# A change to a kernel

A Trainium2 kernel in raw Bass. Each change is traced through the code before it is run; then its result is given, and at the end why.

## The inputs

The reference program's inputs, by name, type and shape:

~~~text
x: float32 [64, 64, 256]
ctx_2048: float32 [64, 64, 256]
L0_ffn_w_r: float32 [256]
L0_ffn_b_r: float32 []
L0_ffn_w1: float32 [256, 1024]
L0_ffn_b1: float32 [1024]
L0_ffn_w2: float32 [1024, 256]
L0_ffn_b2: float32 [256]
L1_xattn_Wi: float32 [768, 16]
L1_xattn_bi: float32 [16]
L1_xattn_Wf: float32 [768, 16]
L1_xattn_bf: float32 [16]
L1_xattn_ln_scale: float32 [256]
L1_ffn_w1: float32 [1024, 256]
L1_ffn_b1: float32 [1024]
L1_ffn_ln_g: float32 [1024]
L1_ffn_ln_b: float32 [1024]
L1_ffn_w2: float32 [256, 1024]
L1_ffn_b2: float32 [256]
L2_xattn_Wq: float32 [256, 256]
L2_xattn_bq: float32 [256]
L2_xattn_Wk: float32 [256, 256]
L2_xattn_bk: float32 [256]
L2_xattn_Wv: float32 [256, 256]
L2_xattn_bv: float32 [256]
L2_xattn_Wo: float32 [256, 256]
L2_xattn_bo: float32 [256]
L2_ffn_w_gate: float32 [1024, 256]
L2_ffn_w_up: float32 [1024, 256]
L2_ffn_w_down: float32 [256, 1024]
L3_xattn_decay: float32 []
L3_xattn_W_in: float32 [256, 256]
L3_xattn_b_in: float32 [256]
L3_xattn_W_out: float32 [256, 256]
L3_xattn_b_out: float32 [256]
L3_xattn_gamma: float32 [256]
L3_xattn_beta: float32 [256]
L3_ffn_kernel: float32 [256, 256]
L3_ffn_bias: float32 [256]
~~~

## The kernel

This version passes the check below. Parts that the changes do not touch are left out, as marked.

~~~python
from contextlib import ExitStack
import numpy as np
import concourse.bass as bass
from concourse import mybir
ALU = mybir.AluOpType
ACT = mybir.ActivationFunctionType
AX = mybir.AxisListType
F32 = mybir.dt.float32
BF16 = mybir.dt.bfloat16
P = 128
B, L, D = 64, 64, 256
N = B * L
# ... lines 13 to 20 left out
KEEP = L // 2
LN_EPS = 1e-5
MAGIC = 12582912.0
BIG = 1.0e30
class Scope:
    def __init__(self, nc, ctx, name):
        self.nc, self.ctx, self.name, self.sems = nc, ctx, name, []
        ctx.callback(self.close)
    def sb(self, name, shape, dt=F32):
        return self.ctx.enter_context(self.nc.sbuf_tensor(f"{self.name}_{name}", shape, dt))
    def ps(self, name, shape, dt=F32):
        return self.ctx.enter_context(self.nc.psum_tensor(f"{self.name}_{name}", shape, dt))
    def sem(self, name):
        self.sems.append(self.nc.alloc_semaphore(name=f"{self.name}_{name}"))
        return self.sems[-1]
    def close(self):
        if self.sems:
            self.nc.clear_and_free_semaphores(self.sems)
            self.nc.all_engine_barrier()
class Steps:
    def __init__(self, engine, done, per, i=0):
        self.engine, self.done, self.per, self.i, self.n = engine, done, per, i, 0
    def __call__(self, instruction):
        self.n += 1
        instruction.then_inc(self.done, 1)
        self.engine.wait_ge(self.done, self.i * self.per + self.n)
    def end(self):
        assert self.n == self.per, (self.n, self.per)
def held(engine, value):
    return value if isinstance(value, int) else engine.snap(value)
def spread(ap, dim, n):
    return ap.unsqueeze(dim).to_broadcast(list(ap.shape[:dim]) + [n] + list(ap.shape[dim:]))
def first_attention(nc, io, X, CT, ident, identb, zq, ck, o_dram, r_dram, ST, wsum):
    R = 9 * DH0
    RM = R + 3
    LAG = 3
    BUFS = 4
    UNITS = 2 * T
    PAIRS = T // 2
    GROUP_IN = 16 * 4
    SCALE = float(DH0) ** -0.5
    RING = (0, 1, 2, 0, 1, 2, 1, 2)
    VALUES_AT = {(3, 1): (0, 0), (1, 1): (1, 1)}
    LEAD = 12
    WEIGHTS = 9
    with ExitStack() as ctx:
        s = Scope(nc, ctx, "ratt")
        Q9 = s.sb("Q9", [P, BUFS, NH0, 2, D], BF16)
        K9 = s.sb("K9", [P, BUFS, NH0, 2, D], BF16)
        E = s.sb("E", [P, 4, 4, KC, D])
        V9 = s.sb("V9", [P, 2, KC, NH0, 32])
        nmax = s.sb("nmax", [P, 2, NH0, 2])
        rest = s.sb("rest", [P, 2, NH0, 2])
        zero = s.sb("zero", [P, NH0, 2])
        parts = s.sb("parts", [P, 2, P], BF16)
        rows = s.sb("rows", [2 * 3 * NH0, 2, P], BF16)
        ones = s.sb("ones", [3, D], BF16)
        O = s.sb("O", [P, 2, 4, 2, D])
        num = s.sb("num", [P, 2, 2, D])
        den = s.sb("den", [P, 2, 2, D])
        inv = s.sb("inv", [P, 2, L])
        C = s.sb("C", [P, 2, 2, D])
        Z = s.sb("Z", [P, 2, D])
        CS = s.sb("CS", [P, 3, 2, D], BF16)
        ZS = s.sb("ZS", [P, 3, 2, D], BF16)
        product = s.sb("product", [P, KC, 4, L])
        stats, mv = s.sb("stats", [P, 2, 6]), s.sb("mv", [P, 2, 2])
        veps, rstd, shift = s.sb("veps", [P, 2]), s.sb("rstd", [P, 2]), s.sb("shift", [P, 2, 2])
        eps, mhalf, none = s.sb("eps", [P, 2]), s.sb("mhalf", [P, 2]), s.sb("none", [P, 2])
        decay, keep = s.sb("decay", [P, 1]), s.sb("keep", [P, 3])
        one, powers, flip = s.sb("one", [P, P]), s.sb("powers", [P, L]), s.sb("flip", [P, L])
        factors, flipped, col = s.sb("factors", [P, L]), s.sb("flipped", [P, L]), s.sb("col", [P, 1])
        wdiag, wrow = flipped, factors
        psS = s.ps("psS", [P, 3, 512])
        psT = s.ps("psT", [P, 2, 2, KC, D])
        psO = s.ps("psO", [P, 2, D])
        psM = psS[:, 0, 0:P // 2].bitcast(BF16)
        ready, v_set, ident_set, expd, w_steps, w_spread = (
            s.sem(x) for x in ("ready", "v_set", "ident_set", "expd", "w_steps", "w_spread"))
        decay_in, ones_set, ones_in = s.sem("decay_in"), s.sem("ones_set"), s.sem("ones_in")
# ... lines 101 to 110 stand in the diff
            s.sem(x) for x in ("scores", "maxed", "pool_step", "split", "turned", "row_out"))
        row_in = [s.sem(f"row_in{b}") for b in range(2)]
        to_dram = [s.sem(f"to_dram{b}") for b in range(2)]
        d_in = [s.sem(f"d_in{b}") for b in range(2)]
        r_out = [s.sem(f"r_out{b}") for b in range(2)]
        o_back = [s.sem(f"o_back{b}") for b in range(2)]
        written, exped, v_in, pv, o_out = (s.sem(x) for x in ("written", "exped", "v_in", "pv", "o_out"))
        inverted, scaled, added = s.sem("inverted"), s.sem("scaled"), s.sem("added")
        x_dram = io["x"].rearrange("(t u) l d -> t (u l) d", u=2)
        c_dram = io["ctx_2048"].rearrange("(t u) l d -> t (u l) d", u=2)
        def is_unit(n):
            return 0 <= n < UNITS
        def is_pair(a):
            return 0 <= a < PAIRS
        def at(n, r):
            a, left = divmod(n + LEAD - r, 4)
            return a if left == 0 and is_pair(a) else None
        job, jobs = {}, 0
        for n in range(-LEAD, UNITS + LAG + 1):
            for p in range(4):
                if is_unit(n - LAG):
                    job["shift", n - LAG, p] = jobs
                    jobs += 1
                if p == 1 and at(n, 1) is not None:
                    job["turn", at(n, 1)] = jobs
                    jobs += 1
        with nc.Block() as block:
            @block.sync
            def _(sp):
                def load_x(a):
                    if a > 1:
                        sp.wait_ge(x_in[a % 2], a // 2 * 16)
                    sp.dma_start(X[:, 2 * a:2 * a + 2, :],
                                 x_dram[2 * a:2 * a + 2].rearrange("t p d -> p t d")).then_inc(x_in[a % 2], 16)
                def load_c(a):
                    if a > 1:
                        sp.wait_ge(c_third, a - 1)
                    sp.dma_start(C[:, a % 2],
                                 c_dram[2 * a:2 * a + 2].rearrange("t p d -> p t d")).then_inc(c_in[a % 2], 16)
# ... lines 150 to 163 stand in the diff
                    sp.dma_start(Q9[0:R, g % BUFS].rearrange("p h u m -> p (h u m)"), spread(q, 1, 3)).then_inc(
# ... lines 165 to 171 stand in the diff
                                     k).then_inc(group_in[g % BUFS], 16)
                def bring_row(n):
                    u, buf = n % 2, n // 2 % BUFS
                    sp.wait_ge(row_out, n + 1)
                    for c in range(2):
                        sp.dma_start(Q9[R:RM, buf, :, u, c * P:(c + 1) * P],
                                     rows[c * 3 * NH0:(c + 1) * 3 * NH0, u, :]).then_inc(row_in[u], 16)
                def out(a):
                    sp.wait_ge(o_out, a * 4 + 4)
                    for g in range(4):
                        to = o_dram.rearrange("a (w g) c m -> a g c w m", g=4)[a, g]
                        sp.dma_start(to, O[32 * g:32 * g + DH0 + 1, a % 2].rearrange(
                            "p w u m -> p w (u m)")).then_inc(to_dram[a % 2], 16)
                def sums_back(a):
                    sp.wait_ge(to_dram[a % 2], a // 2 * 64 + 64)
                    sp.dma_start(inv[:, a % 2], o_dram[a][:, DH0, :].rearrange(
                        "w (k m) -> w k m", k=8)).then_inc(d_in[a % 2], 16)
                def inverses_out(a):
                    sp.wait_ge(inverted, a + 1)
                    sp.dma_start(r_dram.rearrange("a w (k m) -> (a w k) m", k=8)[a * P:(a + 1) * P],
                                 inv[:, a % 2]).then_inc(r_out[a % 2], 16)
                def back(a):
                    sp.wait_ge(r_out[a % 2], a // 2 * 16 + 16)
                    sp.dma_start(den[:, a % 2].rearrange("p u m -> p (u m)"), spread(r_dram[a], 1, DH0)).then_inc(
                        o_back[a % 2], 16)
                    sp.dma_start(num[:, a % 2].rearrange("p u m -> p (u m)"), o_dram[a][:, 0:DH0, :]).then_inc(
                        o_back[a % 2], 16)
                sp.dma_start(decay[:], spread(io["L3_xattn_decay"], 0, P)).then_inc(decay_in, 16)
                for n in range(-LEAD - 3, UNITS + 11):
                    if at(n, -3) is not None:
                        load_x(at(n, -3))
                        load_c(at(n, -3))
                    if is_unit(n - 1):
                        bring_row(n - 1)
                    if n % 2 and is_unit(n + 3):
                        load_q((n + 3) // 2)
                    if n % 2 == 0 and is_unit(n + 2):
                        load_k((n + 2) // 2)
                    c = n // 4 - 2
                    if n % 4 == 0:
                        if is_pair(c - 1):
                            inverses_out(c - 1)
                        if is_pair(c):
                            out(c)
                    if n % 4 == 1 and is_pair(c):
                        sums_back(c)
                    if n % 4 == 2 and is_pair(c - 1):
                        back(c - 1)
                    for part in range(3):
                        if at(n, 3 + part) is not None:
                            store_c(at(n, 3 + part), part)
                        if at(n, 6 + part) is not None:
                            store_z(at(n, 6 + part), part)
                    if n == -LEAD + 1:
                        sp.wait_ge(ones_set, 1)
                        for buf in range(BUFS):
                            sp.dma_start(K9[R:RM, buf].rearrange("p h u m -> p (h u) m"),
                                         spread(ones[:], 1, 2 * NH0)).then_inc(ones_in, 16)
            @block.gpsimd
            def _(pool):
                gp = nc.gpsimd
                gp.memset(mhalf[:], -0.5).then_inc(ready, 1)
                gp.memset(eps[:], LN_EPS).then_inc(ready, 1)
                gp.memset(none[:], 0.0).then_inc(ready, 1)
                gp.memset(ident[:], 0.0).then_inc(ready, 1)
                pool.wait_ge(ready, 4)
                gp.affine_select(out=ident[:], in_=ident[:], compare_op=ALU.not_equal, fill=1.0, base=0,
                                 pattern=[[-1, P]], channel_multiplier=1).then_inc(ready, 1)
                gp.memset(one[:], 1.0).then_inc(ready, 1)
                gp.memset(flip[:], 0.0).then_inc(ready, 1)
                gp.memset(ones[:], 1.0).then_inc(ones_set, 1)
                pool.wait_ge(ready, 7)
                for n in range(2):
                    gp.affine_select(out=flip[:], in_=flip[:], compare_op=ALU.not_equal, fill=1.0,
                                     base=1 - L - n * L, pattern=[[1, L]], channel_multiplier=1).then_inc(ready, 1)
                    pool.wait_ge(ready, 8 + n)
                gp.memset(zero[:], 0.0).then_inc(v_set, 1)
                gp.memset(parts[:], 0.0).then_inc(v_set, 1)
                gp.memset(V9[:], 0.0).then_inc(v_set, 1)
                pool.wait_ge(v_set, 3)
                gp.memset(V9[:, :, :, :, DH0:DH0 + 1], 1.0).then_inc(v_set, 1)
                pool.wait_ge(v_set, 4)
                def root(a):
                    pool.wait_ge(z_agg, a * 2 + 2)
                    gp.tensor_tensor(veps[:], mv[:, :, 1], eps[:], ALU.add).then_inc(z_pool, 1)
                    pool.wait_ge(z_pool, a * 3 + 1)
                    if a > 0:
                        pool.wait_ge(z_done, a * 2)
                    gp.tensor_tensor(rstd[:], veps[:], mhalf[:], ALU.pow).then_inc(z_pool, 1)
                    pool.wait_ge(z_pool, a * 3 + 2)
                    gp.tensor_tensor(shift[:, 0], mv[:, :, 0], rstd[:], ALU.mult).then_inc(z_pool, 1)
                    pool.wait_ge(z_pool, a * 3 + 3)
                    gp.tensor_tensor(shift[:, 1], none[:], shift[:, 0], ALU.subtract).then_inc(z_shift, 1)
                def rest_of_z(a):
# ... lines 266 to 274 stand in the diff
                    pool.wait_ge(written, job["turn", a] + 1)
# ... lines 276 to 284 stand in the diff
                    if a == 0:
                        pool.wait_ge(w_steps, WEIGHTS)
                    if a > 0:
                        pool.wait_ge(st_done, a)
                    gp.tensor_tensor(product[:].rearrange("p k b l -> p (k b) l"),
                                     CT[:, :, a * 4 * L:(a + 1) * 4 * L].rearrange("p k (b l) -> p k b l", l=L),
                                     spread(spread(wrow[:], 1, 4), 1, KC), ALU.mult).then_inc(weighed, 1)
                def take(m):
                    batch = m // 4 * 4 + m % 2 * 2 + m % 4 // 2
                    pool.wait_ge(exped, job["turn", m // 4] + 1)
                    if m > 1:
                        pool.wait_ge(pv, m - 1)
                    gp.tensor_copy(
                        V9[:, m % 2, :, :, 0:DH0],
                        CT[:, :, batch * L:batch * L + L].rearrange("p k (h r) -> p k h r", r=DH0)).then_inc(v_in, 1)
                def split_max(n):
                    step = Steps(pool, pool_step, 4, n)
                    pool.wait_ge(maxed, n * NH0 + NH0)
                    if n > 1:
                        pool.wait_ge(turned, n - 1)
                    b = n % 2
                    p = parts[:, b, 0:6 * NH0].rearrange("p (c s h) -> p s h c", s=3, h=NH0)
                    step(gp.tensor_tensor(p[:, 0], nmax[:, b], zero[:], ALU.add))
                    step(gp.tensor_tensor(rest[:, 0], nmax[:, b], p[:, 0], ALU.subtract))
                    step(gp.tensor_tensor(p[:, 1], rest[:, 0], zero[:], ALU.add))
                    step(gp.tensor_tensor(rest[:, 1], rest[:, 0], p[:, 1], ALU.subtract))
                    gp.tensor_tensor(p[:, 2], rest[:, 1], zero[:], ALU.add).then_inc(split, 1)
                    step.end()
                def scale_and_add(a):
                    pool.wait_ge(o_back[a % 2], a // 2 * 32 + 32)
                    gp.tensor_tensor(num[:, a % 2], num[:, a % 2], den[:, a % 2], ALU.mult).then_inc(scaled, 1)
                    pool.wait_ge(scaled, a + 1)
                    to = X[:, 2 * a:2 * a + 2, :]
                    gp.tensor_tensor(to, to, num[:, a % 2], ALU.add).then_inc(added, 1)
                for n in range(-LEAD, UNITS + 14):
                    if is_unit(n - LAG):
                        take(n - LAG)
                    if is_unit(n - 1):
                        split_max(n - 1)
# ... lines 324 to 332 stand in the diff
                        weigh(at(n, 4))
                    if at(n, 6) is not None:
                        rest_of_z(at(n, 6))
                    if at(n, 7) is not None:
                        third_of_z(at(n, 7))
            @block.tensor
            def _(pe):
                def score(n, h):
                    buf = n // 2 % BUFS
                    if h == 0 and n % 2 == 0:
                        pe.wait_ge(group_in[buf], n // 8 * GROUP_IN + GROUP_IN)
                    if h == 0 and n > 1:
                        pe.wait_ge(row_out, n - 1)
                    if h in (1, 2) and n > 0:
                        pe.wait_ge(maxed, n * NH0 + (h - 2))
                    if h > 2:
                        pe.wait_ge(maxed, n * NH0 + (h - 2 if h < 6 else h - 1))
                    for c in range(2):
                        mm = nc.tensor.matmul(psS[:, RING[h], c * D:(c + 1) * D],
                                              Q9[0:R, buf, h, n % 2, c * P:(c + 1) * P], K9[0:R, buf, h, n % 2, :],
                                              start=True, stop=True)
                    mm.then_inc(scores, 1)
                def turn_max(n):
                    pe.wait_ge(split, n + 1)
                    if is_unit(n + 1):
                        pe.wait_ge(maxed, (n + 1) * NH0 + 4)
                    nc.tensor.transpose(psM, parts[:, n % 2, :], identb[:]).then_inc(turned, 1)
                def shift_scores(m, p, e):
                    h, u, buf, j = 2 * p + e, m % 2, m // 2 % BUFS, job["shift", m, p]
                    if p == 0 and e == 0:
                        pe.wait_ge(row_in[u], m // 2 * 32 + 32)
                    if e == 0 and j > 1:
                        pe.wait_ge(exped, j - 1)
                    for c in range(KC):
                        mm = nc.tensor.matmul(psT[:, j % 2, e, c, :], K9[0:RM, buf, h, u, c * P:(c + 1) * P],
                                              Q9[0:RM, buf, h, u, :], start=True, stop=True)
                    if e == 1:
                        mm.then_inc(written, 1)
                def turn_context(a):
                    j = job["turn", a]
                    pe.wait_ge(c_in[a % 2], a // 2 * 16 + 16)
                    if j > 1:
                        pe.wait_ge(exped, j - 1)
                    for k in range(KC):
                        for t in range(2):
                            mm = nc.tensor.transpose(psT[:, j % 2, 0, k, t * P:(t + 1) * P],
                                                     C[:, a % 2, t, k * P:(k + 1) * P], ident[:])
                    mm.then_inc(written, 1)
                def values(m, q):
                    if q == 0:
                        pe.wait_ge(v_in, m + 1)
                        if m > 0:
                            pe.wait_ge(o_out, m)
                    pe.wait_ge(exped, job["shift", m, 2 * q + 1] + 1)
                    for c in range(KC):
                        for g in range(4):
                            mm = nc.tensor.matmul(psO[32 * g:32 * g + 32, q, :], V9[:, m % 2, c, q * 4 + g, :],
                                                  E[:, m % 2 * 2 + q, g, c, :], start=(c == 0), stop=(c == KC - 1),
                                                  skip_group_check=True)
                    if q == 1:
                        mm.then_inc(pv, 1)
                pe.wait_ge(ready, 9)
                for n in range(-LEAD, UNITS + LAG + 1):
                    m = n - LAG
                    if n == -LEAD:
                        pe.wait_ge(w_steps, WEIGHTS - 1)
                        nc.tensor.matmul(psS[:, 2, 0:L], one[0:L, :], wdiag[0:L, :], start=True, stop=True).then_inc(
                            w_spread, 1)
                    if n == 0:
                        pe.wait_ge(v_set, 4)
                        pe.wait_ge(ones_in, 16 * BUFS)
                        pe.wait_ge(ident_set, 1)
                        pe.wait_ge(w_steps, WEIGHTS)
                    for p in range(4):
                        for e in range(2):
                            if is_unit(n):
                                score(n, 2 * p + e)
                            if is_unit(m):
                                shift_scores(m, p, e)
                            if (p, e) in VALUES_AT:
                                ago, q = VALUES_AT[p, e]
                                if is_unit(m - ago):
                                    values(m - ago, q)
                        if p == 1 and at(n, 1) is not None:
                            turn_context(at(n, 1))
                        if p == 2 and is_unit(n - 1):
                            turn_max(n - 1)
            @block.scalar
            def _(act):
                sc = nc.scalar
                def row(n):
                    act.wait_ge(turned, n + 1)
                    if n > 1:
                        act.wait_ge(row_in[n % 2], n // 2 * 32)
                    sc.copy(rows[:, n % 2, :], psM[0:6 * NH0]).then_inc(row_out, 1)
                def exp(m, p):
                    j = job["shift", m, p]
                    act.wait_ge(written, j + 1)
                    if p == 0 and m > 1:
                        act.wait_ge(pv, m - 1)
                    sc.activation(E[:, m % 2 * 2 + p // 2, 2 * (p % 2):2 * (p % 2) + 2], psT[:, j % 2], ACT.Exp,
                                  scale=SCALE).then_inc(exped, 1)
                def take_context(a):
                    j = job["turn", a]
                    act.wait_ge(written, j + 1)
                    sc.copy(CT[:, :, a * 2 * P:(a + 1) * 2 * P], psT[:, j % 2, 0]).then_inc(exped, 1)
                def leave(m):
                    a, w = m // 4, m % 4
                    act.wait_ge(pv, m + 1)
                    if w == 0 and a > 1:
                        act.wait_ge(to_dram[a % 2], a // 2 * 64)
                    O_ = O[:, a % 2].rearrange("p (b q) u m -> p b q u m", b=2)
                    sc.copy(O_[:, w // 2, :, w % 2, :], psO[:]).then_inc(o_out, 1)
                def normalise(a):
                    act.wait_ge(z_shift, a + 1)
                    if a > 0:
                        act.wait_ge(z_third, a)
                    for t in range(2):
                        sc.activation(Z[:, t], X[:, 2 * a + t, :], ACT.Identity, bias=shift[:, 1, t:t + 1],
                                      scale=rstd[:, t:t + 1]).then_inc(z_done, 1)
# ... lines 453 to 464 stand in the diff
                for n in range(-LEAD, UNITS + LAG + 1):
                    m = n - LAG
                    for p in range(4):
                        if is_unit(m):
                            exp(m, p)
                        if p == 1 and is_unit(m - 1):
                            leave(m - 1)
                        if p == 1 and at(n, 1) is not None:
                            take_context(at(n, 1))
                        if p == 2 and is_unit(n - 1):
                            row(n - 1)
                    if at(n, 2) is not None:
                        first_of_c(at(n, 2))
                    if at(n, 4) is not None:
                        normalise(at(n, 4))
                    if at(n, 5) is not None:
                        first_of_z(at(n, 5))
            @block.vector
            def _(dve):
                v = nc.vector
                def take_stats(a):
                    dve.wait_ge(x_in[a % 2], a // 2 * 16 + 16)
                    if a > 0:
                        dve.wait_ge(z_agg, a * 2)
                    for t in range(2):
                        v.bn_stats(stats[:, t, :], X[:, 2 * a + t, :]).then_inc(z_stats, 1)
                def aggregate(a):
                    dve.wait_ge(z_stats, a * 2 + 2)
                    if a > 0:
                        dve.wait_ge(z_shift, a)
                    for t in range(2):
                        v.bn_aggr(mv[:, t, :], stats[:, t, :]).then_inc(z_agg, 1)
                def sum_context(a):
                    dve.wait_ge(weighed, a + 1)
                    v.tensor_reduce(ST[:, :, 4 * a:4 * a + 4], product[:], AX.X, ALU.add).then_inc(st_done, 1)
                def maximum(n, h):
                    dve.wait_ge(scores, n * NH0 + (h + 1))
                    v.tensor_reduce(nmax[:, n % 2, h, :], psS[:, RING[h]].rearrange("p (c t) -> p c t", c=2), AX.X,
                                    ALU.max, negate=True).then_inc(maxed, 1)
                def invert(a):
                    dve.wait_ge(d_in[a % 2], a // 2 * 16 + 16)
                    if a > 1:
                        dve.wait_ge(added, a - 1)
                    v.reciprocal(inv[:, a % 2], inv[:, a % 2]).then_inc(inverted, 1)
                def weights():
                    step = Steps(dve, w_steps, WEIGHTS)
                    dve.wait_ge(expd, 1)
                    dve.wait_ge(ready, 9)
                    step(v.tensor_scalar(keep[:, 1:2], keep[:, 0:1], 1.0, None, ALU.add))
                    step(v.reciprocal(keep[:, 2:3], keep[:, 1:2]))
                    step(v.tensor_scalar(factors[:], one[:, 0:L], keep[:, 2:3], None, ALU.mult))
                    step(v.tensor_tensor_scan(powers[:], factors[:], one[:, 0:L], 0.0, ALU.mult, ALU.add))
                    step(v.tensor_reduce(wsum[:], powers[:], AX.X, ALU.add))
                    step(v.tensor_tensor(flipped[:], powers[:], flip[:], ALU.mult))
                    step(v.tensor_reduce(col[:], flipped[:], AX.X, ALU.add))
                    step(v.tensor_scalar(wdiag[:], ident[:, 0:L], col[:, 0:1], None, ALU.mult))
                dve.wait_ge(ready, 9)
                v.tensor_copy(identb[:], ident[:]).then_inc(ident_set, 1)
                weights()
                for n in range(-LEAD, UNITS + 8):
                    if is_unit(n):
                        if n > 1:
                            dve.wait_ge(split, n - 1)
                        for h in range(NH0):
                            maximum(n, h)
                    if n % 4 == 3 and is_pair(n // 4 - 2):
# ... lines 531 to 538 stand in the diff
                        dve.wait_ge(w_spread, 1)
                        v.tensor_copy(wrow[:], psS[:, 2, 0:L]).then_inc(w_steps, 1)
def pipeline(engine, front, back):
    front(0, 0)
    front(1, 1)
    back(0, 0)
    with engine.Fori(0, NG // 2 - 1) as h:
        front(h * 2 + 2, 0)
        back(h * 2 + 1, 1)
        front(h * 2 + 3, 1)
        back(h * 2 + 2, 0)
    back(NG - 1, 1)
def rounds(engine, step, last):
    step(0, 0)
    step(1, 1)
    with engine.Fori(1, NG // 2 - 1) as h:
        step(h * 2, 0)
        step(h * 2 + 1, 1)
    for g in range(NG - 2, last + 1):
        step(g, g % 2)
def every_group(engine, step, last):
    for g in range(last + 1):
        step(g, g % 2)
def is_group(g):
    return not isinstance(g, int) or 0 <= g < NG
def later(g, rounds):
    return not isinstance(g, int) or g >= rounds
class Norm:
    def __init__(self, nc, s, X, eps=LN_EPS):
        self.nc, self.X, self.eps_value = nc, X, eps
        self.stats = s.sb("stats", [P, G, 6])
        self.mv = s.sb("mv", [P, G, 2])
        self.veps = s.sb("veps", [P, G])
        self.rstd = s.sb("rstd", [P, G])
        self.mhalf = s.sb("mhalf", [P, G])
        self.eps = s.sb("eps", [P, G])
        self.set = s.sem("norm_set")
        self.stats_done, self.veps_done = s.sem("stats_done"), s.sem("veps_done")
        self.rstd_done, self.normed = s.sem("rstd_done"), s.sem("normed")
    def constants(self, pool):
        self.nc.gpsimd.memset(self.mhalf[:], -0.5).then_inc(self.set, 1)
        self.nc.gpsimd.memset(self.eps[:], self.eps_value).then_inc(self.set, 1)
        pool.wait_ge(self.set, 2)
    def on_pool(self, pool, g):
        pool.wait_ge(self.stats_done, g * G + G)
        self.nc.gpsimd.tensor_tensor(self.veps[:], self.mv[:, :, 1], self.eps[:], ALU.add).then_inc(self.veps_done, 1)
        pool.wait_ge(self.veps_done, g + 1)
        self.nc.gpsimd.tensor_tensor(self.rstd[:], self.veps[:], self.mhalf[:], ALU.pow).then_inc(self.rstd_done, 1)
    def on_vector(self, dve, g, Z):
        self.take_stats(dve, g)
        self.normalise(dve, g, Z)
    def take_stats(self, dve, g):
        for j in range(G):
            self.nc.vector.bn_stats(self.stats[:, j, :], self.X[:, g * G + j, :])
        dve.drain()
        for j in range(G):
            self.nc.vector.bn_aggr(self.mv[:, j, :], self.stats[:, j, :]).then_inc(self.stats_done, 1)
    def normalise(self, dve, g, Z):
        dve.wait_ge(self.rstd_done, g + 1)
        dve.wait_ge(self.stats_done, g * G + G)
        for j in range(G):
            self.nc.vector.tensor_scalar(Z[:, j, :], self.X[:, g * G + j, :], self.mv[:, j, 0:1],
                                         self.rstd[:, j:j + 1], ALU.subtract, ALU.mult).then_inc(self.normed, 1)
def selected_ffn(nc, io, X, ident):
    FC = FF // P
    SL = 2 * KEEP
    with ExitStack() as ctx:
        s = Scope(nc, ctx, "sffn")
        norm = Norm(nc, s, X)
        W1 = s.sb("W1", [P, KC, FF])
        W2 = s.sb("W2", [P, FC, D])
        b1 = s.sb("b1", [P, FC])
        b2 = s.sb("b2", [P, D])
        wr = s.sb("wr", [P, D])
        br = s.sb("br", [P, 1])
        Z = s.sb("Z", [P, 2, G, D])
        zw = s.sb("zw", [P, D])
        sc = s.sb("sc", [P, 2, G])
        same = s.sb("same", [P, P])
        own = s.sb("own", [P, L])
        before = s.sb("before", [P, L])
# ... lines 620 to 822 left out
class Heads:
# ... lines 824 to 845 left out
    def expand(self, sp, g, keys, free):
        for half in range(2):
            if free[half] is not None:
# ... lines 849 to 905 left out
def gated_attention(nc, io, X, CT, ident, identb, KX, VB, rows_dram):
    NG2 = 2 * NH
    GH = G * NH
    MX_ROW, A_ROW, ROWS = L, L + 3 * HC, L + 3 * HC + 6
    LOW = -3.0e38
    with ExitStack() as ctx:
# ... lines 912 to 928 left out
        pair = s.sb("pair", [GH, 3, P])
# ... lines 930 to 954 left out
        def at(n):
            return n // G, n % G
        with nc.Block() as block:
            @block.sync
            def _(sp):
                with nc.allow_non_contiguous_dma(reason="16 gates for each feature"):
                    for part, W in enumerate((WZ, WC, WV_)):
                        for n, name in enumerate(("Wi", "Wf")):
                            sp.dma_start(W[:, :, n * NH:(n + 1) * NH],
                                         io["L1_xattn_" + name][part * D:(part + 1) * D, :].rearrange(
# ... lines 965 to 1014 left out
            def _(pool):
# ... lines 1016 to 1037 left out
                def split_rows(g):
                    step = Steps(pool, split_steps, 4, g)
                    x = pair[:, 0:2]
# ... lines 1041 to 1055 left out
            def _(dve):
# ... lines 1057 to 1074 left out
                def running_maximum(g):
# ... lines 1076 to 1080 left out
                    step(v.tensor_copy(pair[:, 0], psG[0:GH, 0:P]))
                    for u in range(2):
                        x = pair[:, 0, u * L:(u + 1) * L]
                        step(v.tensor_tensor_scan(pair[:, 2, u * L:(u + 1) * L], x, x, LOW, ALU.max, ALU.max))
                    step(v.tensor_scalar(pair[:, 1], pair[:, 2], -1.0, None, ALU.mult))
# ... lines 1086 to 1190 left out
            def _(pe):
# ... lines 1192 to 1227 left out
                def turn_maximum(g):
                    pe.wait_ge(pair_steps, g * PPER + PPER - 1)
                    nc.tensor.transpose(psG[:, 0:GH], pair[:, 2], ident[0:GH, 0:GH]).then_inc(m_turned, 1)
# ... lines 1231 to 1436 left out
class Rounded:
# ... lines 1438 to 1473 left out
    def on_vector(self, dve, g, w, part):
        v, Z = self.nc.vector, self.Z
        if part == 0:
            self.norm.take_stats(dve, g)
        if part == 1:
            self.norm.normalise(dve, g, Z)
        if part == 2:
# ... lines 1481 to 1493 left out
        if part == 3:
# ... lines 1495 to 1609 left out
def normed_ffn(nc, io, X, ident, identb, bias_dram):
# ... lines 1611 to 1614 left out
    with ExitStack() as ctx:
# ... lines 1616 to 1679 left out
        with nc.Block() as block:
# ... lines 1681 to 1688 left out
            def _(pool):
# ... lines 1690 to 1698 left out
                def root(g):
                    pool.wait_ge(z_stats, g * G + G)
                    gp.tensor_tensor(zveps[:], zmv[:, :, 1], ln_eps[:], ALU.add).then_inc(z_pool, 1)
                    pool.wait_ge(z_pool, g * 4 + 1)
                    gp.tensor_tensor(zrstd[:], zveps[:], mhalf[:], ALU.pow).then_inc(z_rstd, 1)
                    pool.wait_ge(z_rstd, g + 1)
                    gp.tensor_tensor(zu[:, 0], zmv[:, :, 1], zrstd[:], ALU.mult).then_inc(z_pool, 1)
                    pool.wait_ge(z_pool, g * 4 + 2)
                    gp.tensor_tensor(zu[:, 1], zu[:, 0], zrstd[:], ALU.mult).then_inc(z_pool, 1)
                    pool.wait_ge(z_pool, g * 4 + 3)
                    gp.tensor_tensor(zu[:, 2], zu[:, 1], rms_eps[:], ALU.add).then_inc(z_pool, 1)
                    pool.wait_ge(z_pool, g * 4 + 4)
                    gp.tensor_tensor(zr[:], zu[:, 2], mhalf[:], ALU.pow).then_inc(z_r, 1)
# ... lines 1712 to 1736 left out
                root(0)
                split_inverse(0)
                for g in range(NG + 2):
# ... lines 1740 to 1743 left out
                    if is_group(g + 1):
                        root(g + 1)
# ... lines 1746 to 2278 left out
def gated_ffn(nc, io, X, ident, identb, late, ST, wsum, sums):
# ... lines 2280 to 2282 left out
    with ExitStack() as ctx:
# ... lines 2284 to 2291 left out
        S = s.sb("S", [P, 2, HALF])
# ... lines 2293 to 2333 left out
        with nc.Block() as block:
            @block.gpsimd
            def _(pool):
# ... lines 2337 to 2343 left out
                def root(g):
                    pool.wait_ge(z_stats, g * G + G)
                    gp.tensor_tensor(zveps[:], zmv[:, :, 1], ln_eps[:], ALU.add).then_inc(z_pool, 1)
                    pool.wait_ge(z_pool, g * 4 + 1)
                    gp.tensor_tensor(zrstd[:], zveps[:], mhalf[:], ALU.pow).then_inc(z_rstd, 1)
                    pool.wait_ge(z_rstd, g + 1)
                    gp.tensor_tensor(zu[:, 0], zmv[:, :, 1], zrstd[:], ALU.mult).then_inc(z_pool, 1)
                    pool.wait_ge(z_pool, g * 4 + 2)
                    gp.tensor_tensor(zu[:, 1], zu[:, 0], zrstd[:], ALU.mult).then_inc(z_pool, 1)
                    pool.wait_ge(z_pool, g * 4 + 3)
                    gp.tensor_tensor(zu[:, 2], zu[:, 1], rms_eps[:], ALU.add).then_inc(z_pool, 1)
                    pool.wait_ge(z_pool, g * 4 + 4)
                    gp.tensor_tensor(zr[:], zu[:, 2], mhalf[:], ALU.pow).then_inc(z_r, 1)
# ... lines 2357 to 2359 left out
                root(0)
                for g in range(NG + 1):
                    if is_group(g - 1):
                        rms_root(g - 1)
                    if is_group(g + 1):
                        root(g + 1)
# ... lines 2366 to 3110 left out
~~~

## The check

Each version is built for the chip and then run in the instruction-level simulator with its race detector on. The run must end, and the outputs must be finite and agree with the reference within bounds. A version can fail by a data race, a semaphore race, a deadlock, NaN or inf, wrong values, a read of memory that it has not written, or a refusal by the build. The simulator fills memory that was never written with NaN and refuses most reads of bytes that still belong to an earlier tile. The race detector takes semaphore waits and drains, with what follows from them, as order. Queue order serves between TensorE's matmuls and transposes, except in the row-tile case below; on another engine it does not order a compute instruction's write after an earlier compute instruction's read, whatever the distance. It also counts as data races, when nothing orders them, two engines on one PSUM bank and 32-partition quadrant, reads included; two matmuls from different row tiles of one tiling mode into one bank and quadrant; and two Pool instructions in which different Q7 cores both read or both write the same 16 partitions, the cores being counted from each operand's start partition. A wait on an engine's compute instruction covers its earlier compute instructions. Most reads of SBUF or PSUM bytes last written under another tensor's name are refused, padding included.

## Change 1, to the kernel above

~~~diff
--- before.py
+++ after.py
@@ -101,10 +101,10 @@
         x_in = [s.sem(f"x_in{w}") for w in range(2)]
         c_in = [s.sem(f"c_in{w}") for w in range(2)]
         z_stats, z_agg, z_pool, z_shift, z_done = (s.sem(x) for x in ("z_stats", "z_agg", "z_pool", "z_shift", "z_done"))
-        z_first, z_rest, z_second, z_third, z_out = (
-            s.sem(x) for x in ("z_first", "z_rest", "z_second", "z_third", "z_out"))
-        c_first, c_rest, c_second, c_third, c_out = (
-            s.sem(x) for x in ("c_first", "c_rest", "c_second", "c_third", "c_out"))
+        z_first, z_rest, z_second, z_third = (s.sem(x) for x in ("z_first", "z_rest", "z_second", "z_third"))
+        c_first, c_rest, c_second, c_third = (s.sem(x) for x in ("c_first", "c_rest", "c_second", "c_third"))
+        z_out = [s.sem(f"z_out{part}") for part in range(3)]
+        c_out = [s.sem(f"c_out{part}") for part in range(3)]
         weighed, st_done = s.sem("weighed"), s.sem("st_done")
         group_in = [s.sem(f"group_in{n}") for n in range(BUFS)]
         scores, maxed, pool_step, split, turned, row_out = (
@@ -150,14 +150,15 @@
                 def store_c(a, part):
                     sp.wait_ge((c_first, c_second, c_third)[part], a + 1)
                     sp.dma_start(ck.rearrange("r s a h u m -> s a h r (u m)")[part, a],
-                                 CS[:, part].rearrange("p u m -> p (u m)")).then_inc(c_out, 16)
+                                 CS[:, part].rearrange("p u m -> p (u m)")).then_inc(c_out[part], 16)
                 def store_z(a, part):
                     sp.wait_ge((z_first, z_second, z_third)[part], a + 1)
                     sp.dma_start(zq.rearrange("s r a h u m -> s a h r (u m)")[part, a],
-                                 ZS[:, part].rearrange("p u m -> p (u m)")).then_inc(z_out, 16)
+                                 ZS[:, part].rearrange("p u m -> p (u m)")).then_inc(z_out[part], 16)
                 def load_q(g):
                     pair, b = g // 2, g % 2
-                    sp.wait_ge(z_out, pair * 48 + 48)
+                    for part in range(3):
+                        sp.wait_ge(z_out[part], pair * 16 + 16)
                     if g >= BUFS:
                         sp.wait_ge(written, job["shift", 2 * (g - BUFS) + 1, 3] + 1)
                     q = zq.rearrange("s r a (b h) u m -> (s r) a b (h u m)", b=2)[:, pair, b, :]
@@ -165,7 +166,8 @@
                         group_in[g % BUFS], 16)
                 def load_k(g):
                     pair, b = g // 2, g % 2
-                    sp.wait_ge(c_out, pair * 48 + 48)
+                    for part in range(3):
+                        sp.wait_ge(c_out[part], pair * 16 + 16)
                     k = ck.rearrange("r s a (b h) u m -> (r s) a b (h u m)", b=2)[:, pair, b, :]
                     for part in range(3):
                         sp.dma_start(K9[24 * part:24 * part + 24, g % BUFS].rearrange("p h u m -> p (h u m)"),
@@ -266,9 +268,13 @@
                     pool.wait_ge(z_first, a + 1)
                     gp.tensor_tensor(Z[:], Z[:], ZS[:, 0], ALU.subtract).then_inc(z_rest, 1)
                     pool.wait_ge(z_rest, a + 1)
+                    if a > 0:
+                        pool.wait_ge(z_out[1], a * 16)
                     gp.tensor_copy(ZS[:, 1], Z[:]).then_inc(z_second, 1)
                 def third_of_z(a):
                     pool.wait_ge(z_second, a + 1)
+                    if a > 0:
+                        pool.wait_ge(z_out[2], a * 16)
                     gp.tensor_tensor(ZS[:, 2], Z[:], ZS[:, 1], ALU.subtract).then_inc(z_third, 1)
                 def rest_of_c(a):
                     pool.wait_ge(c_first, a + 1)
@@ -276,9 +282,13 @@
                     gp.tensor_tensor(C[:, a % 2], C[:, a % 2], CS[:, 0], ALU.subtract).then_inc(c_rest, 1)
                 def second_of_c(a):
                     pool.wait_ge(c_rest, a + 1)
+                    if a > 0:
+                        pool.wait_ge(c_out[1], a * 16)
                     gp.tensor_copy(CS[:, 1], C[:, a % 2]).then_inc(c_second, 1)
                 def third_of_c(a):
                     pool.wait_ge(c_second, a + 1)
+                    if a > 0:
+                        pool.wait_ge(c_out[2], a * 16)
                     gp.tensor_tensor(CS[:, 2], C[:, a % 2], CS[:, 1], ALU.subtract).then_inc(c_third, 1)
                 def weigh(a):
                     pool.wait_ge(exped, job["turn", a] + 1)
@@ -324,9 +334,9 @@
                     if n % 4 == 1 and is_pair(n // 4 - 4):
                         scale_and_add(n // 4 - 4)
                     if at(n, 2) is not None:
-                        rest_of_c(at(n, 2))
+                        root(at(n, 2))
                     if at(n, 3) is not None:
-                        root(at(n, 3))
+                        rest_of_c(at(n, 3))
                         second_of_c(at(n, 3))
                     if at(n, 4) is not None:
                         third_of_c(at(n, 4))
@@ -453,12 +463,12 @@
                 def first_of_z(a):
                     act.wait_ge(z_done, a * 2 + 2)
                     if a > 0:
-                        act.wait_ge(z_out, a * 48)
+                        act.wait_ge(z_out[0], a * 16)
                     sc.copy(ZS[:, 0], Z[:]).then_inc(z_first, 1)
                 def first_of_c(a):
                     act.wait_ge(c_in[a % 2], a // 2 * 16 + 16)
                     if a > 0:
-                        act.wait_ge(c_out, a * 48)
+                        act.wait_ge(c_out[0], a * 16)
                     sc.copy(CS[:, 0], C[:, a % 2]).then_inc(c_first, 1)
                 act.wait_ge(decay_in, 16)
                 sc.activation(keep[:, 0:1], decay[:], ACT.Exp, scale=-1.0).then_inc(expd, 1)
@@ -531,8 +541,7 @@
                         invert(n // 4 - 2)
                     if at(n, 1) is not None:
                         take_stats(at(n, 1))
-                    if at(n, 2) is not None:
-                        aggregate(at(n, 2))
+                        aggregate(at(n, 1))
                     if at(n, 6) is not None:
                         sum_context(at(n, 6))
                     if n == -LEAD + 2:
~~~

### Trace

1. The hunks in order.
 - Hunk 1: `z_out` and `c_out` become lists of three semaphores, one for each part. The other z_ and c_ names stay.
 - Hunk 2: `store_c` and `store_z` increment `c_out[part]` and `z_out[part]`. `load_q` waits for `z_out[0..2] >= pair*16+16` in place of one wait for 48.
 - Hunk 3: `load_k` does the same on `c_out`.
 - Hunk 4: `rest_of_z` and `third_of_z` (Pool) wait for `z_out[1]` and `z_out[2]` at `a*16` before they write ZS[:,1] and ZS[:,2].
 - Hunk 5: `second_of_c` and `third_of_c` do so on `c_out[1]` and `c_out[2]`, for CS[:,1] and CS[:,2].
 - Hunk 6: in the Pool loop `root` moves from r=3 to r=2, and `rest_of_c` from r=2 to r=3.
 - Hunk 7: ACT's `first_of_z` and `first_of_c` wait for `z_out[0]` and `c_out[0]` at `a*16` in place of `a*48`, before they write ZS[:,0] and CS[:,0].
 - Hunk 8: DVE's `aggregate` moves from r=2 to r=1, right behind `take_stats`.

2. Placement. `at(n, r)` gives pair a at n = 4a-12+r. For a=0: turn -11, `first_of_c` -10, `root` -10, `rest_of_c` and `second_of_c` -9, `normalise` and `third_of_c` -8, `first_of_z` -7, `rest_of_z` -6, `third_of_z` -5. Each of these is 4 later for a=1.

3. Semaphore counts. Could `z_out[0] >= 16(a+1)` be met by increments of two stores together? `store_z(a+1, 0)` waits for `z_first >= a+2`, and `first_of_z(a+1)` waits for `z_out[0] >= (a+1)*16` before it increments. The earlier store has therefore landed in full. Parts 1 and 2 have the same loop through `rest_of_z` and `third_of_z`, and the c side through its own functions. At pair 0 `load_q` needs 16 on each of the three, which makes the same 48 increments as before. No wait can be met by mixed increments. The DMA page of the Trainium skill says that two DMAs in flight on one semaphore can fill each other's count; here only one is in flight per semaphore.

4. Deadlock through the moved calls. `aggregate(a)` on DVE at 4a-11 waits for `z_stats >= 2a+2`, from the `bn_stats` just ahead of it, and for `z_shift >= a`, from `root(a-1)` at 4a-14. `root(a)` at 4a-10 waits for `z_agg >= 2a+2` (DVE at 4a-11) and `z_done >= 2a` (`normalise(a-1)`, ACT at 4a-12). `normalise(a-1)` waits for `z_third >= a-1`, from `third_of_z(a-2)` at 4a-13. Every supplier stands earlier. The new Pool wait `c_out[1] >= 16a` at 4a-9 needs `store_c(a-1, 1)`, which SP issues at 4a-12, and `c_out[2]` needs one from 4a-11. No cycle appears in the printed lines.

5. mv, veps, rstd and shift. `aggregate(a)` overwrites mv after `z_shift >= a`, the last instruction of `root(a-1)`, which covers its reads of mv. rstd is rewritten after `z_done >= 2a`, so `normalise(a-1)` has read rstd and shift; the writes of shift come later on Pool. veps for pair a: the reader in `root(a-1)` is covered by Pool's own wait for `z_pool >= (a-1)*3+3`. The stats buffer is rewritten after `z_agg >= 2a`. This group is ordered.

6. CS[:,1] and CS[:,2]. `second_of_c(a+1)` overwrites CS[:,1], which `third_of_c(a)` reads. Between them stands `c_rest >= a+2`, from `rest_of_c(a+1)`, a later Pool instruction than `third_of_c(a)`. A wait on it covers the earlier one. The store's read of CS[:,1] is covered by `c_out[1]`. CS[:,2] is read by its store only, and `c_out[2]` covers that.

7. ZS[:,0]. `rest_of_z(a)` reads it on Pool in `Z[:] - ZS[:, 0]`; `first_of_z(a+1)` writes it on ACT. The old wait for 48 implied `z_third`. Does the new one leave a gap? `normalise(a+1)` stands ahead of `first_of_z(a+1)` on ACT and waits for `z_third >= a+1`, from `third_of_z(a)`, behind `rest_of_z(a)` on Pool. That closes it for every a, since a+1 > 0.

8. CS[:,0]. The Pool reader is `gp.tensor_tensor(C[:, a % 2], C[:, a % 2], CS[:, 0], ALU.subtract)` in `rest_of_c(a)`; the next writer is `sc.copy(CS[:, 0], C[:, a % 2])` in `first_of_c(a+1)` on ACT. The old `c_out >= 48(a+1)` needed the part 2 store, hence `c_third`, hence the reader finished. The new `c_out[0] >= 16(a+1)` needs only `store_c(a, 0)`, which waits for `c_first >= a+1`, signalled by ACT itself. Something else would have to order the Pool read.

9. A middle pair first, a=5. The ACT queue reaches `normalise(5)` before `first_of_c(6)`. It waits for `z_third >= 5`, from `third_of_z(4)` at n = 16-12+7 = 11. `rest_of_c(5)` is at n = 20-12+3 = 11 too, and the Pool body calls r=3 before r=7. So that wait covers the read. This holds for every a > 0.

10. Now a=0. `normalise(0)` skips the `z_third` wait under `if a > 0`. It waits for `z_shift >= 1`, from `root(0)`. In the old loop `rest_of_c(0)` at -10 preceded `root(0)` at -9 and would have been covered; now `root(0)` is at -10 and `rest_of_c(0)` at -9, so it is not.
 The ACT waits from there to `first_of_c(1)` at -6 are these:
 - `take_context(1)` at -7 waits for `written >= 2`. On PE, `turn_context(1)` has j=1, so it waits only for `c_in[1] >= 16`. PE's earlier waits are `ready`, `w_steps >= 8` and `c_in[0]`.
 - `first_of_z(0)` waits for `z_done >= 2`, ACT's own.
 - `first_of_c(1)` waits for `c_in[1] >= 16` and `c_out[0] >= 16`.

11. Can those DMAs carry Pool's progress? `load_c(1)` is issued at SP n=-11 with no wait, as a > 1 is false. `store_c(0, 0)` is issued at n=-9, and the SP waits ahead of it are `ones_set >= 1` and `c_first >= 1`. The Pool increments involved, `ready`, `ones_set` and `z_shift`, all precede `rest_of_c(0)`. Units start at n=0, so `exp`, `row` and `leave` add no wait before n=-6. Nothing orders the Pool read of CS[:,0] before the ACT write for pair 1.

12. Weighing. Step 4 finds no deadlock, and the counts in step 3 are sound. The unordered pair in steps 10 and 11 is in the semaphore graph on every schedule, whatever the timing. In time the read probably comes first, so the values would likely be right, but between Pool and ACT the race detector takes only semaphores and drains, with what follows from them, as order. The forecast is a data race on CS[:,0] between Pool's `rest_of_c(0)` and ACT's `first_of_c(1)`.

Verdict before the run: it fails with a data race (chance of passing: 4 in 100).

### Result

The version failed with a data race.

~~~text
RaceCondition: Single-core race (core 0)
WRITE(ratt_CS) without proper synchronization with prior op READ(ratt_CS) which is Pool instruction #24, but this WRITE is only synchronized with Pool instructions through #23.
Prior Instruction I-1080 :  PL TensorTensor wait:S[ratt_written]>=1 out=[dt.float32@ratt_C_set:[[1024, 128], [1, 512]]] in=[dt.float32@ratt_C_set:[[1024, 128], [1, 512]], dt.bfloat16@ratt_CS_set:[[1536, 128], [1, 512]]] op=AluOpType.subtract  update:S[ratt_c_rest]++1
Current Instruction I-6983 : ACT TensorCopy wait:S[ratt_c_out0]>=16 out=[dt.bfloat16@ratt_CS_set:[[1536, 128], [1, 512]]] in=[dt.float32@ratt_C_set+512:[[1024, 128], [1, 512]]]  update:S[ratt_c_first]++1
~~~

## Trying a fix

Steps 8, 10 and 11 found this fault. I-1080 is `rest_of_c(0)`, Pool #24; I-6983 is `first_of_c(1)`, whose `c_out0 >= 16` reaches Pool #23 only. The `c_out[0]` line dropped the implied order. ACT needs `c_rest >= a` there, which also keeps the moved calls.

~~~diff
--- before.py
+++ after.py
@@ -470,4 +470,5 @@
                     if a > 0:
                         act.wait_ge(c_out[0], a * 16)
+                        act.wait_ge(c_rest, a)
                     sc.copy(CS[:, 0], C[:, a % 2]).then_inc(c_first, 1)
                 act.wait_ge(decay_in, 16)
~~~

`c_rest >= a` comes from `rest_of_c(a-1)` on Pool at 4a-13, before ACT reaches `first_of_c(a)` at 4a-10, so no cycle arises. The next increment, in `rest_of_c(a)`, waits for `c_first >= a+1` and so follows this wait. ZS[:,0] is already covered through `z_third` in `normalise`. The remaining risk is a second race, hidden by this one, from the moved `root` and `aggregate`; the printed waits order their buffers, so a pass is expected. Chance of passing: 92 in 100.

The patched version passed the check.

The run confirms that `c_rest >= a` orders the pair; the patched version was not run on a chip. It cures the fault and keeps the split semaphores and moved calls. From pair 1 on, `normalise` already covers the read. No other printed place needs mending. One reading is false: "`c_out0 >= 16` reaches Pool #23 only". That store waits for `c_first`, ACT's own signal; the order with Pool comes from `z_shift >= 1` in `normalise(0)`.

## Why change 1 failed

By the check's text, only semaphore waits and drains, with what follows from them, order Pool and ACT. Before the change the total of 48 carried `c_third`, and `root(0)` behind `rest_of_c(0)` protected the first pair a second time.

The Trainium skill's architecture page calls unsynchronised access by two engines a real hazard, so a chip is exposed too. The read probably comes first, so damage may be rare; not run.

The trace in hindsight. The trace reached the real cause. Steps 8 to 11 are the deciding ones and hold, the loop positions and the middle trip among them. The result confirms the race that step 12 forecast, and the patched version shows that no second fault stood behind it. Step 12's remark that values would likely be right remains untested. No step leaned on left-out lines.

To carry over. When one counted DMA semaphore is split by part, list what the old total implied through the other parts' stores, and recheck each buffer's reader for a middle pair and for the first, where `if a > 0` guards drop waits. A moved call can change what a remaining wait covers for any pair.
